# All bias rows moved into one rounded high/low table added by short float32r matmuls, with the staging buffers and the remaining bias row laid out again

A Trainium2 kernel in raw Bass, reviewed for correctness before it was run.

## The reference

~~~python
import numpy as np
import jax
import jax.numpy as jnp
def _softmax(x, axis=-1):
    return jax.nn.softmax(x, axis=axis)
def _gelu(x):
    return jax.nn.gelu(x, approximate=True)
def _silu(x):
    return jax.nn.silu(x)
def _sigmoid(x):
    return jax.nn.sigmoid(x)
def _layernorm(x, axis=-1, eps=1e-05):
    m = jnp.mean(x, axis=axis, keepdims=True)
    v = jnp.var(x, axis=axis, keepdims=True)
    return (x - m) / jnp.sqrt(v + eps)
def _scatter_add(tgt, idx, src, axis=0):
    return tgt.at[idx].add(src)
def _segment_sum(src, seg, n):
    return jax.ops.segment_sum(src, seg, n)
kernel_name = 'mk_gnn_resnorm_d2_gnn_r16_7bb477'
def setup_inputs(seed: int=0):
    np.random.seed(seed)
    _w = jnp.asarray
    def _rec_inputs():
        import jax
        import jax.numpy as jnp
        _gk = jax.random.key(seed)
        x = -8.776e-05 + 1 * jax.random.normal(jax.random.fold_in(_gk, 1), (625, 512), jnp.float32)
        src = jax.random.randint(jax.random.fold_in(_gk, 2), (10000,), 0, 625, jnp.int32)
        dst = jax.random.randint(jax.random.fold_in(_gk, 3), (10000,), 0, 625, jnp.int32)
        _o = jnp.argsort(dst, stable=True)
        src = src[_o]
        dst = dst[_o]
        edge_attr_128 = 0.000283511 + 1.00007 * jax.random.normal(jax.random.fold_in(_gk, 11), (10000, 128), jnp.float32)
        edge_type_2 = jax.random.randint(jax.random.fold_in(_gk, 13), (10000,), 0, 2, jnp.int32)
        return (x, src, dst, edge_attr_128, edge_type_2)
    x, src, dst, edge_attr_128, edge_type_2 = _rec_inputs()
    def _L0_gnn_setup():
        import jax, jax.numpy as jnp
        import numpy as np
        N, E = (625, 9375)
        HD, ED = (512, 128)
        BN_EPS = 1e-05
        key = jax.random.key(seed)
        ks = jax.random.split(key, 16)
        s = 0.02
        return {'h': jax.random.normal(ks[0], (N, HD), jnp.float32), 'edge_index': jax.random.randint(ks[1], (2, E), 0, N, jnp.int32), 'edge_attr': jax.random.normal(ks[2], (E, ED), jnp.float32), 'W1': jax.random.normal(ks[3], (HD, HD + ED), jnp.float32) * s, 'b1': jnp.zeros((HD,), jnp.float32), 'W2': jax.random.normal(ks[4], (HD, HD), jnp.float32) * s, 'b2': jnp.zeros((HD,), jnp.float32), 'W_ih': jax.random.normal(ks[5], (3 * HD, HD), jnp.float32) * s, 'W_hh': jax.random.normal(ks[6], (3 * HD, HD), jnp.float32) * s, 'b_ih': jnp.zeros((3 * HD,), jnp.float32), 'b_hh': jnp.zeros((3 * HD,), jnp.float32), 'gamma': jnp.ones((HD,), jnp.float32), 'beta': jnp.zeros((HD,), jnp.float32), 'run_mean': jnp.zeros((HD,), jnp.float32), 'run_var': jnp.ones((HD,), jnp.float32)}
    _L0_gnn_all = _L0_gnn_setup()
    _L0_gnn_in = {k: v for k, v in _L0_gnn_all.items() if k in ('W1', 'b1', 'W2', 'b2', 'W_ih', 'W_hh', 'b_ih', 'b_hh', 'gamma', 'beta', 'run_mean', 'run_var')}
    del _L0_gnn_all
    def _L1_gnn_setup():
        import jax, jax.numpy as jnp
        import numpy as np
        NUM_RELATIONS = 2
        NUM_BASES = 30
        HIDDEN = 512
        N_NODES = 625
        N_EDGES = 10000
        def rgcn_gate_layer(x, row, col, edge_type, basis, att, gate_w, root, bias):
            H = x.shape[1]
            w = jnp.einsum('rb,bio->rio', att, basis)
            x_j = x[col]
            msgs = []
            for r in range(NUM_RELATIONS):
                gate = jax.nn.sigmoid(x_j @ gate_w[r, :, 0])
                msgs.append(gate[:, None] * x_j @ w[r])
            msg = jnp.where((edge_type == 0)[:, None], msgs[0], msgs[1])
            agg = jax.ops.segment_sum(msg, row, num_segments=x.shape[0])
            return agg + x @ root + bias
        key = jax.random.key(seed)
        ks = jax.random.split(key, 16)
        H, R, B = (HIDDEN, NUM_RELATIONS, NUM_BASES)
        bound = 1.0 / np.sqrt(B * H)
        u = lambda k, shape: jax.random.uniform(k, shape, jnp.float32, -bound, bound)
        inp = {'x': jax.random.normal(ks[0], (N_NODES, H), jnp.float32), 'edge_index': jax.random.randint(ks[1], (2, N_EDGES), 0, N_NODES, jnp.int32), 'edge_type': jax.random.randint(ks[2], (N_EDGES,), 0, R, jnp.int32), 'basis1': u(ks[3], (B, H, H)), 'att1': u(ks[4], (R, B)), 'gate_w1': u(ks[5], (R, H, 1)), 'root1': u(ks[6], (H, H)), 'bias1': u(ks[7], (H,)), 'basis2': u(ks[8], (B, H, H)), 'att2': u(ks[9], (R, B)), 'gate_w2': u(ks[10], (R, H, 1)), 'root2': u(ks[11], (H, H)), 'bias2': u(ks[12], (H,))}
        return inp
    _L1_gnn_all = _L1_gnn_setup()
    _L1_gnn_in = {k: v for k, v in _L1_gnn_all.items() if k in ('basis1', 'att1', 'gate_w1', 'root1', 'bias1', 'basis2', 'att2', 'gate_w2', 'root2', 'bias2')}
    del _L1_gnn_all
    return {'x': x, 'src': src, 'dst': dst, 'edge_attr_128': edge_attr_128, 'edge_type_2': edge_type_2, 'L0_gnn_W1': _L0_gnn_in['W1'], 'L0_gnn_b1': _L0_gnn_in['b1'], 'L0_gnn_W2': _L0_gnn_in['W2'], 'L0_gnn_b2': _L0_gnn_in['b2'], 'L0_gnn_W_ih': _L0_gnn_in['W_ih'], 'L0_gnn_W_hh': _L0_gnn_in['W_hh'], 'L0_gnn_b_ih': _L0_gnn_in['b_ih'], 'L0_gnn_b_hh': _L0_gnn_in['b_hh'], 'L0_gnn_gamma': _L0_gnn_in['gamma'], 'L0_gnn_beta': _L0_gnn_in['beta'], 'L0_gnn_run_mean': _L0_gnn_in['run_mean'], 'L0_gnn_run_var': _L0_gnn_in['run_var'], 'L1_gnn_basis1': _L1_gnn_in['basis1'], 'L1_gnn_att1': _L1_gnn_in['att1'], 'L1_gnn_gate_w1': _L1_gnn_in['gate_w1'], 'L1_gnn_root1': _L1_gnn_in['root1'], 'L1_gnn_bias1': _L1_gnn_in['bias1'], 'L1_gnn_basis2': _L1_gnn_in['basis2'], 'L1_gnn_att2': _L1_gnn_in['att2'], 'L1_gnn_gate_w2': _L1_gnn_in['gate_w2'], 'L1_gnn_root2': _L1_gnn_in['root2'], 'L1_gnn_bias2': _L1_gnn_in['bias2']}
def reference(x, src, dst, edge_attr_128, edge_type_2, L0_gnn_W1, L0_gnn_b1, L0_gnn_W2, L0_gnn_b2, L0_gnn_W_ih, L0_gnn_W_hh, L0_gnn_b_ih, L0_gnn_b_hh, L0_gnn_gamma, L0_gnn_beta, L0_gnn_run_mean, L0_gnn_run_var, L1_gnn_basis1, L1_gnn_att1, L1_gnn_gate_w1, L1_gnn_root1, L1_gnn_bias1, L1_gnn_basis2, L1_gnn_att2, L1_gnn_gate_w2, L1_gnn_root2, L1_gnn_bias2):
    import jax
    import jax.numpy as jnp
    def _L0_gnn_ref(h, edge_index, edge_attr, W1, b1, W2, b2, W_ih, W_hh, b_ih, b_hh, gamma, beta, run_mean, run_var):
        import jax, jax.numpy as jnp
        import numpy as np
        N, E = (625, 9375)
        HD, ED = (512, 128)
        BN_EPS = 1e-05
        src, dst = (edge_index[0], edge_index[1])
        m_in = jnp.concatenate([h[src], edge_attr], axis=1)
        m = jax.nn.relu(m_in @ W1.T + b1) @ W2.T + b2
        agg = jax.ops.segment_sum(m, dst, num_segments=h.shape[0])
        gi = agg @ W_ih.T + b_ih
        gh = h @ W_hh.T + b_hh
        i_r, i_z, i_n = jnp.split(gi, 3, axis=1)
        h_r, h_z, h_n = jnp.split(gh, 3, axis=1)
        r = jax.nn.sigmoid(i_r + h_r)
        z = jax.nn.sigmoid(i_z + h_z)
        n = jnp.tanh(i_n + r * h_n)
        h_new = (1.0 - z) * n + z * h
        bn = gamma * (h_new - run_mean) * jax.lax.rsqrt(run_var + BN_EPS) + beta
        return h + bn
    def _L1_gnn_ref(x, edge_index, edge_type, basis1, att1, gate_w1, root1, bias1, basis2, att2, gate_w2, root2, bias2):
        import jax, jax.numpy as jnp
        import numpy as np
        NUM_RELATIONS = 2
        NUM_BASES = 30
        HIDDEN = 512
        N_NODES = 625
        N_EDGES = 10000
        def rgcn_gate_layer(x, row, col, edge_type, basis, att, gate_w, root, bias):
            H = x.shape[1]
            w = jnp.einsum('rb,bio->rio', att, basis)
            x_j = x[col]
            msgs = []
            for r in range(NUM_RELATIONS):
                gate = jax.nn.sigmoid(x_j @ gate_w[r, :, 0])
                msgs.append(gate[:, None] * x_j @ w[r])
            msg = jnp.where((edge_type == 0)[:, None], msgs[0], msgs[1])
            agg = jax.ops.segment_sum(msg, row, num_segments=x.shape[0])
            return agg + x @ root + bias
        row, col = (edge_index[0], edge_index[1])
        h = jax.nn.relu(rgcn_gate_layer(x, row, col, edge_type, basis1, att1, gate_w1, root1, bias1))
        out = rgcn_gate_layer(h, row, col, edge_type, basis2, att2, gate_w2, root2, bias2)
        return out
    edge_index = jnp.stack([src, dst])
    x = _layernorm(x + _L0_gnn_ref(x, edge_index, edge_attr_128, L0_gnn_W1, L0_gnn_b1, L0_gnn_W2, L0_gnn_b2, L0_gnn_W_ih, L0_gnn_W_hh, L0_gnn_b_ih, L0_gnn_b_hh, L0_gnn_gamma, L0_gnn_beta, L0_gnn_run_mean, L0_gnn_run_var), axis=-1)
    x = _layernorm(x + _L1_gnn_ref(x, edge_index, edge_type_2, L1_gnn_basis1, L1_gnn_att1, L1_gnn_gate_w1, L1_gnn_root1, L1_gnn_bias1, L1_gnn_basis2, L1_gnn_att2, L1_gnn_gate_w2, L1_gnn_root2, L1_gnn_bias2), axis=-1)
    return x
_drawn_inputs = setup_inputs
def setup_inputs(seed=0):
    import zlib
    import numpy as np
    out = dict(_drawn_inputs(seed))
    spreads = {'L0_gnn_b1': (0.0, 0.1),
     'L0_gnn_b2': (0.0, 0.1),
     'L0_gnn_b_ih': (0.0, 0.436),
     'L0_gnn_b_hh': (0.0, 0.635),
     'L0_gnn_gamma': (1.0, 0.2),
     'L0_gnn_beta': (0.0, 0.1),
     'L0_gnn_run_mean': (0.0, 0.1),
     'L0_gnn_run_var': (1.0, 0.6)}
    factors = {'L1_gnn_basis1': 8.0,
     'L1_gnn_att1': 8.0,
     'L1_gnn_gate_w1': 8.0,
     'L1_gnn_root1': 8.0,
     'L1_gnn_bias1': 8.0,
     'L1_gnn_basis2': 8.0,
     'L1_gnn_att2': 8.0,
     'L1_gnn_gate_w2': 8.0,
     'L1_gnn_root2': 7.264,
     'L1_gnn_bias2': 8.0}
    for name, (base, spread) in spreads.items():
        noise = np.random.default_rng([zlib.crc32(name.encode()), seed]).standard_normal(out[name].shape)
        drawn = base * np.exp(spread * noise) if base else spread * noise
        out[name] = jnp.asarray(drawn.astype(out[name].dtype))
    for name, factor in factors.items():
        out[name] = (out[name] * factor).astype(out[name].dtype)
    return out
~~~

## The kernel before

This version passed the check below.

Parts that the change does not touch are left out, as marked.

~~~python
from contextlib import ExitStack
import numpy as np
import concourse.bass as bass
from concourse import mybir
from concourse.alu_op_type import AluOpType as ALU
ACT = mybir.ActivationFunctionType
AX = mybir.AxisListType
F32 = mybir.dt.float32
F32R = mybir.dt.float32r
F16 = mybir.dt.float16
BF16 = mybir.dt.bfloat16
I32 = mybir.dt.int32
P = 128
N = 625
NT = 5
NP = NT * P
E = 10000
ET = 80
H = 512
KT = H // P
ED = 128
BASES = 30
REL = 2
UNIT = 4
UNITS = ET // UNIT
TURN = 4
TURNS = UNITS // TURN
EA_BANKS = (5, 7, 6, 6)
QTR = 4
BK = BASES * QTR
CONSTS = 8
WT = H // (QTR * 16)
HALF = NP // 2
RN = REL * NP
EXACT = 4096
GPACK = 32
PACK = 8
BN_EPS = 1e-5
LN_EPS = 1e-5
SLOTS = 2
def plan_jobs():
    jobs = [(("RT", n), "AV"[n % 2]) for n in range(NT)]
    jobs += [(("cnt", 0), "V"), (("cnt", 1), "V")]
    jobs += [(("agg", o, h), "AV"[h]) for o in range(KT) for h in range(2)]
    composed = [(("w", layer, tile), "A") for layer in range(2) for tile in range(WT)]
    jobs.insert(NT + 2, composed.pop(0))
    def source(layer, n):
# ... lines 48 to 81 left out
def gnn_kernel(nc, t):
    jobs = Jobs()
    ctx = ExitStack()
    with ctx:
        def sb(name, shape, dt=F32):
            return ctx.enter_context(nc.sbuf_tensor(name, shape, dt))
        def sem(name):
            return ctx.enter_context(nc.semaphore(name))
        x_sb = sb("x_sb", [P, NT, H])
        xT = sb("xT", [P, KT, NP])
        x1 = sb("x1", [P, NT, H])
        with nc.sbuf_tensor("CT", [P, NT, RN], F32) as CT:
            pass
        CT_r = sb("CT_r", [P, NT, RN], F32R)
        basis = sb("basis", [BK, SLOTS, QTR, 2, H])
        R = sb("R", [P, NT * H])
        RT = sb("RT", [P, KT, NP])
        W2T = sb("W2T", [P, KT, H])
        bn = sb("bn", [P, 2, H])
        ev = sb("ev", [P, 2, H])
        with nc.sbuf_tensor("X", [P, 14 * 1024], F32) as X:
            pass
        with (nc.sbuf_tensor("x_kept", [P, 4608], F32),
              nc.sbuf_tensor("rhi", [P, 2, UNIT, H], F32R) as rhi,
              nc.sbuf_tensor("rlo", [P, 2, UNIT, H], F32R) as rlo,
              nc.sbuf_tensor("oh", [P, 2, UNIT, P], F32R) as oh):
# ... lines 108 to 113 left out
        bn_rows = w_0[:, 0]
        work = X[:, 12032:14032]
        iota = sb("iota", [P, RN], F16)
        ident = sb("ident", [P, P])
        esrc = sb("esrc", [P, ET], I32)
        edst = sb("edst", [P, ET], I32)
        etyp = sb("etyp", [P, ET], I32)
        dstf = sb("dstf", [P, ET])
        keyf = sb("keyf", [P, ET])
        srcf = sb("srcf", [P, ET])
        drow = sb("drow", [ET, P], I32)
        span = sb("span", [ET, 2])
        tab = work[0:1, 0:3 * NT * ET].rearrange("p (q j t) -> p q j t", q=3, j=NT)
        has = work[0:1, 1200:1600].rearrange("p (j t) -> p j t", j=NT)
        has2 = work[0:1, 1600:2000].rearrange("p (j t) -> p j t", j=NT)
        sprow = sb("sprow", [1, 2, ET])
        uspan = sb("uspan", [1, 3, UNITS])
        winf = sb("winf", [1, UNITS + 1])
        winp = sb("winp", [1, 3, UNITS])
        wins = sb("wins", [1, UNITS], I32)
        gspf = sb("gspf", [1, 4, NT])
        flagf = sb("flagf", [1, 1])
        flag = sb("flag", [1, 1], I32)
        gspan = sb("gspan", [1, 3, NT], I32)
        rows = ev[0:1].rearrange("p s n -> p (s n)")
        gbias = W2T[0:2].rearrange("p k n -> p (k n)")[:, 0:3 * H]
        rbias = bn[0:1]
        ones = sb("ones", [2, P])
        pick = sb("pick", [2, P])
        zer = RT[:, 0, 0:H // 2].bitcast(BF16)
        cnt = sb("cnt", [P, NT])
        cntrow = iota[0:1, :].bitcast(F32)
        maskc = sb("maskc", [BK, QTR])
        att = sb("att", [BK, 2, REL])
        sel = sb("sel", [BK, 2, 4, 32])
        gw = sb("gw", [P, 2, KT, REL])
        gate = sb("gate", [P, 2, 2 * NT])
        stat = sb("stat", [P, 2, 6])
# ... lines 152 to 154 left out
        ps = ctx.enter_context(nc.psum_tensor("ps", [P, 8, 512], F32))
        flat = ps[:].rearrange("p b n -> p (b n)")
        eaT = X[:, 0:1024].rearrange("p (s n) -> p s n", s=2)
        gat = X[:, 1024:3072].rearrange("p (s n) -> p s n", s=UNIT)
        pre = x1[:, 0:UNIT]
        W1bT = X[:, 4096:4608]
        W1aT = X[:, 4608:6656].rearrange("p (k n) -> p k n", k=KT)
        u_sb = X[:, 6656:9216].rearrange("p (k n) -> p k n", k=NT)
        ohs = X[:, 9216:11776].bitcast(BF16).rearrange("p (s n) -> p s n", s=UNIT)
        ohd = X[:, 11776:12032].bitcast(BF16).rearrange("p (s n) -> p s n", s=UNIT)
        drowf = X[0:ET, 14032:14160]
        WihT = X[:, 0:6144].rearrange("p (k n) -> p k n", k=KT)
        WhhT = X[:, 6144:12288].rearrange("p (k n) -> p k n", k=KT)
# ... lines 168 to 170 left out
        h1 = x_sb
        root = [xT[:, :, 0:H], W2T[:, :, :]]
        idx_in = sem("idx_in")
        span_in = sem("span_in")
        const_in = sem("const_in")
        w1a_in = sem("w1a_in")
        xt_in = [sem(f"xt_in{n}") for n in range(NT)]
        x_in = sem("x_in")
        w1b_in = sem("w1b_in")
        rows_in = sem("rows_in")
        w2_in = sem("w2_in")
        gbias_in = sem("gbias_in")
        rbias_in = sem("rbias_in")
        gru_in = sem("gru_in")
        ea_in = [sem(f"ea_in{i}") for i in range(2)]
        gat_in = [sem(f"gat_in{i}") for i in range(4)]
        basis_in = [sem(f"basis_in{i}") for i in range(SLOTS)]
        root_in = [sem("root_in0"), sem("root_in1")]
        w_in = [sem("w_in0"), sem("w_in1")]
        w_out = [sem("w_out0"), sem("w_out1")]
        u_out = sem("u_out")
        y_out = sem("y_out")
# ... lines 193 to 221 left out
        sd_ready = sem("sd_ready")
        x1_ready = sem("x1_ready")
        cnt_ready = sem("cnt_ready")
        m_hi_ready = sem("m_hi_ready")
# ... lines 226 to 228 left out
        def drained_by(eng, name):
            e, n = jobs.drains[name]
            eng.wait_ge(drained[e], n)
        def full(eng, name):
            eng.wait_ge(bank_full, jobs.at[name] + 1)
        def windows(eng, tile):
            v = eng.value_load(wins[0:1, bass.ds(tile, 1)], min_val=0, max_val=PACK * PACK * (NT + 1) * UNITS)
            first = (v % PACK).with_bounds(min_val=0, max_val=NT - 1)
            end = (v // PACK % PACK).with_bounds(min_val=1, max_val=NT)
# ... lines 238 to 241 left out
            end = (v // GPACK % GPACK).with_bounds(min_val=1, max_val=UNITS)
            return [first, end, v // (GPACK * GPACK)]
        block = ctx.enter_context(nc.Block())
        @block.sync
        def _(sp):
            for a, b in ((drow[:], t["dstrow"]), (tab, t["tab"]), (ident[:], t["ident"])):
                sp.dma_start(a, b).then_inc(span_in, 16)
            for a, b in ((esrc, t["src"]), (edst, t["dst"]), (etyp, t["typ"]), (iota, t["iota"])):
                sp.dma_start(a[:], b).then_inc(idx_in, 16)
            sp.dma_start(rows, t["rows"]).then_inc(rows_in, 16)
            sp.dma_start(W1aT, t["W1aT"]).then_inc(w1a_in, 16)
            for n in range(NT):
                sp.dma_start(xT[:, :, n * P:(n + 1) * P], t["xT"][:, :, n * P:(n + 1) * P]
                             ).then_inc(xt_in[n], 16)
            for a, b in ((pick, t["pick"]), (maskc, t["maskc"]), (att, t["att"]), (gw, t["gw"])):
                sp.dma_start(a[:], b).then_inc(const_in, 16)
            for i, a in enumerate(t["bn"]):
                sp.dma_start(bn_rows[:, i], a.broadcast_to([P, H])).then_inc(const_in, 16)
            sp.dma_start(W1bT, t["W1bT"]).then_inc(w1b_in, 16)
            sp.dma_start(x_sb[:], t["x"]).then_inc(x_in, 16)
            sp.dma_start(W2T[:], t["W2T"]).then_inc(w2_in, 16)
            def load_basis(c):
                layer, tile, half = c // (2 * WT), c // 2 % WT, c % 2
                if c >= SLOTS:
                    old = c - SLOTS
                    if old % 2:
                        full(sp, ("w", old // (2 * WT), old // 2 % WT))
                    else:
                        sp.wait_ge(basis_used, old // 2 + 1)
                src = t["basis"][layer].rearrange(
                    "b (c w g h s) o -> (b c) w g h (s o)", c=QTR, w=WT, g=4, h=2)[:, tile, :, half]
                sp.dma_start(basis[:, c % SLOTS].rearrange("p g s o -> p g (s o)"),
                             src).then_inc(basis_in[c % SLOTS], 16)
# ... lines 275 to 288 left out
            for name, _ in jobs.list:
                if name[0] == "w":
                    _, layer, tile = name
                    for _ in range(2):
                        if nb < 2 * WT * 2:
                            load_basis(nb)
                            nb += 1
                    drained_by(sp, name)
                    sp.dma_start(t["w"][layer][tile], ev[:, tile % 2]).then_inc(w_out[tile % 2], 16)
                    if tile == WT - 1:
                        for s in range(2):
                            sp.wait_ge(w_out[s], 16 * (layer + 1) * WT // 2)
                        if layer == 1:
                            sp.wait_ge(x1_ready, NT)
                        for r in range(REL):
                            for k in range(KT):
                                src = t["w"][layer].rearrange(
                                    "w (g r c s) o -> r c (w g) s o", g=4, r=REL, c=QTR)[r, k]
                                sp.dma_start(w_sb[layer][:, r, k], src).then_inc(w_in[layer], 16)
                if name == ("agg", KT - 1, 1):
                    full(sp, name)
                    sp.dma_start(gbias, t["gbias"]).then_inc(gbias_in, 16)
                if name == ("in", NT - 1):
                    full(sp, name)
                    sp.dma_start(root[0], t["root"][0]).then_inc(root_in[0], 16)
                    sp.dma_start(root[1], t["root"][1]).then_inc(root_in[1], 16)
                    sp.wait_ge(x1_ready, NT)
                    sp.dma_start(rbias, t["rbias"]).then_inc(rbias_in, 16)
            for n in range(NT):
                sp.wait_ge(out_ready, n + 1)
                sp.dma_start(t["out"][n * P:(n + 1) * P, :], h1[:, n]).then_inc(y_out, 16)
            sp.wait_ge(y_out, 16 * NT)
            sp.wait_ge(u_out, 16 * NT)
        @block.gpsimd
        def _(pool):
            pool.wait_ge(idx_in, 64)
            pool.wait_ge(u_out, 16 * NT)
            for e in range(ET):
                pool.wait_ge(pre_ready, e + 1)
                nc.gpsimd.indirect_dma_start(
                    gat[:, e % 4], None, t["u"][:, :],
                    bass.IndirectOffsetOnAxis(ap=esrc[:, e:e + 1], axis=0)).then_inc(gat_in[e % 4], 16)
        @block.scalar
        def _(act):
# ... lines 333 to 343 left out
            act.wait_ge(var_ready, 1)
            nc.scalar.activation(bn[:, 0], bn[:, 1], ACT.Sqrt).then_inc(std_ready, 1)
            with act.Fori(0, UNITS // 2) as it:
                for h in range(2):
# ... lines 348 to 355 left out
            for name, e in jobs.list:
# ... lines 357 to 361 left out
                if e == "A":
# ... lines 363 to 383 left out
                    ins.then_inc(drained["A"], 1)
                if name == ("agg", KT - 1, 1):
                    act.wait_ge(flag_ready, 1)
                    many = act.value_load(flag[0:1, 0:1], min_val=0, max_val=1)
# ... lines 388 to 392 left out
                if kind == "M":
                    _, layer, m, r = name
                    full(act, name)
                    drained_by(act, ("gate", layer, m))
                    if layer == 0:
                        full(act, ("in", NT - 1))
                    else:
                        full(act, ("out", 0, NT - 1))
                    nc.scalar.activation(Mhi[:, m, r], bank, ACT.Copy,
                                         scale=gate[:, layer, 2 * m + r:2 * m + r + 1]).then_inc(m_hi_ready, 1)
                if kind == "in":
# ... lines 404 to 406 left out
                    nc.scalar.activation(sd[:, 0, 0:1], mv[:, 0, 1:2], ACT.Sqrt,
                                         bias=epst[:, 0:1]).then_inc(sd_ready, 1)
                if kind == "out" and name[1] == 1:
                    act.wait_ge(x1_sum, NT + name[2] + 1)
                    nc.scalar.activation(sd[:, 0, 0:1], mv[:, 0, 1:2], ACT.Sqrt,
                                         bias=epst[:, 0:1]).then_inc(sd_ready, 1)
        @block.vector
        def _(dve):
            steps = [0]
            def step(ins):
                steps[0] += 1
                ins.then_inc(dve_step, 1)
                dve.wait_ge(dve_step, steps[0])
            dve.nop().then_inc(hot_ready, UNITS * UNIT)
            dve.nop().then_inc(oh_ready, NT * UNIT)
            dve.memset(ones[:], 1.0)
            dve.memset(epst[:], LN_EPS)
            dve.memset(sel[:], 0.0)
            step(dve.memset(winf[:, 0:1], 0.0))
            dve.memset(zer, 0.0).then_inc(setup_ready, 1)
            dve.wait_ge(span_in, 48)
            step(dve.tensor_scalar(drow[:], drow[:], P.bit_length() - 1, None, ALU.arith_shift_right))
            step(dve.tensor_copy(drowf, drow[:]))
            dve.tensor_reduce(span[:, 0:1], drowf, AX.X, ALU.min)
            dve.tensor_reduce(span[:, 1:2], drowf, AX.X, ALU.max).then_inc(span_ready, 1)
            dve.wait_ge(idx_in, 64)
            dve.tensor_copy(srcf[:], esrc[:])
            dve.tensor_copy(dstf[:], edst[:])
            step(dve.tensor_copy(keyf[:], etyp[:]))
            step(dve.tensor_scalar(keyf[:], keyf[:], 0.0, float(NP), ALU.not_equal, ALU.mult))
            step(dve.tensor_tensor(keyf[:], keyf[:], srcf[:], ALU.add))
            dve.wait_ge(span_row, 1)
            step(dve.tensor_copy(sprow[:, 0:2], ps[0:1, 4, 0:2 * ET].rearrange("p (q t) -> p q t", q=2)))
            by_unit = sprow[:, 0:2].rearrange("p q (u s) -> p q u s", s=UNIT)
            dve.tensor_reduce(uspan[:, 0], by_unit[:, 0], AX.X, ALU.min)
            step(dve.tensor_reduce(uspan[:, 1], by_unit[:, 1], AX.X, ALU.max))
            step(nc.vector.scalar_tensor_tensor(out=uspan[:, 2], in0=uspan[:, 1], scalar=1.0,
                                                in1=uspan[:, 0], op0=ALU.add, op1=ALU.subtract))
            step(dve.tensor_tensor_scan(winf[:, 1:UNITS + 1], uspan[:, 2], uspan[:, 2], 0.0, ALU.add, ALU.bypass))
            dve.tensor_scalar(winp[:, 1], uspan[:, 1], 1.0, None, ALU.add)
            step(dve.tensor_tensor(winp[:, 2], winf[:, 0:UNITS], uspan[:, 0], ALU.subtract))
            step(dve.tensor_scalar(winp[:, 2], winp[:, 2], float(NT), float(PACK), ALU.add, ALU.mult))
            step(dve.tensor_tensor(winp[:, 2], winp[:, 2], winp[:, 1], ALU.add))
            step(dve.tensor_scalar(winp[:, 2], winp[:, 2], float(PACK), None, ALU.mult))
            dve.tensor_tensor(wins[:], winp[:, 2], uspan[:, 0], ALU.add)
            rows_of = [sprow[:, q:q + 1, :].broadcast_to([1, NT, ET]) for q in range(2)]
            dve.tensor_tensor(has, rows_of[0], tab[:, 0], ALU.is_le)
            step(dve.tensor_tensor(has2, rows_of[1], tab[:, 0], ALU.is_ge))
            step(dve.tensor_tensor(has, has, has2, ALU.mult))
            step(dve.tensor_tensor(has2, has, tab[:, 2], ALU.mult))
            dve.tensor_reduce(gspf[:, 0], has2, AX.X, ALU.max)
            step(dve.tensor_tensor(has, has, tab[:, 1], ALU.mult))
            step(dve.tensor_reduce(gspf[:, 1], has, AX.X, ALU.max))
            step(dve.tensor_scalar(gspf[:, 0], gspf[:, 0], -1.0, float(ET), ALU.mult, ALU.add))
            step(dve.tensor_scalar(gspf[:, 0], gspf[:, 0], float(ET - 1), None, ALU.min))
            step(nc.vector.scalar_tensor_tensor(out=gspf[:, 1], in0=gspf[:, 0], scalar=1.0,
                                                in1=gspf[:, 1], op0=ALU.add, op1=ALU.max))
            step(dve.tensor_scalar(gspf[:, 1], gspf[:, 1], float(UNIT - 1), None, ALU.add))
            step(dve.tensor_copy(gspan[:, 0:2], gspf[:, 0:2]))
            step(dve.tensor_scalar(gspan[:, 0:2], gspan[:, 0:2], UNIT.bit_length() - 1, None, ALU.arith_shift_right))
            step(dve.tensor_copy(gspf[:, 0:2], gspan[:, 0:2]))
            step(dve.tensor_tensor(gspf[:, 2], gspf[:, 1], gspf[:, 0], ALU.subtract))
# ... lines 469 to 472 left out
            step(dve.tensor_scalar(gspf[:, 3], gspf[:, 3], float(GPACK), None, ALU.mult))
            dve.tensor_tensor(gspan[:, 2], gspf[:, 3], gspf[:, 0], ALU.add).then_inc(spans_in_sbuf, 1)
            dve.wait_ge(spans_in_sbuf, 1)
            ahead = unit_span(dve, 0)
# ... lines 477 to 487 left out
            dve.nop().then_inc(lo_ready, UNIT)
            dve.wait_ge(const_in, 16 * CONSTS)
            step(dve.tensor_scalar(bn[:, 1], bn_rows[:, 3], BN_EPS, None, ALU.add))
            dve.nop().then_inc(var_ready, 1)
# ... lines 492 to 516 left out
            def one_hots(it, h, j, before):
                if before is None:
                    dve.wait_ge(sums_done, it * TURN + h + 1)
                for s in range(UNIT):
                    if before is not None:
                        dve.wait_ge(oh_free, (j + before) * UNIT + s + 1)
                    dve.tensor_scalar(oh[:, h % 2, s], iota[:, bass.ds(j * P, P)],
                                      dstf[:, bass.ds(it * (TURN * UNIT) + h * UNIT + s, 1)], None,
                                      ALU.is_equal).then_inc(oh_ready, 1)
            def unit(it, h, bounds, last=False):
                first, end, before = bounds
                one_hots(it, h, first, None)
# ... lines 529 to 538 left out
                return ahead
            def turn(it, last=False):
                bounds = windows(dve, it * TURN)
                for h in range(TURN):
# ... lines 543 to 550 left out
            last.then_inc(cnt_ready, 1)
            def layer_norm(rows_in, rows_out, turn, done):
                dve_bn = dve.bn_stats(stat[:, 0], rows_in)
                step(dve_bn)
# ... lines 555 to 557 left out
                dve.tensor_scalar(rows_out, rows_in, mv[:, 0, 0:1], sd[:, 0, 1:2], ALU.subtract,
                                  ALU.mult).then_inc(done, 1)
            for name, e in jobs.list:
                kind = name[0]
                bank = ps[:, jobs.bank(name)]
                if e == "V":
# ... lines 564 to 570 left out
                    elif kind == "agg":
                        ins = dve.tensor_copy(aggT[:, name[1], HALF:NP], bank[:, 0:HALF])
                    elif kind == "hn":
                        drained_by(dve, ("r", name[1]))
                        ins = dve.tensor_tensor(gru[:, 2], bank, gru[:, 0], ALU.mult)
                    elif kind == "in":
                        drained_by(dve, ("hn", name[1]))
                        ins = dve.tensor_tensor(gru[:, 2], bank, gru[:, 2], ALU.add)
                    elif kind == "M":
                        _, layer, m, r = name
                        dve.wait_ge(m_hi_ready, layer * NT * REL + m * REL + r + 1)
                        ins = nc.vector.scalar_tensor_tensor(
                            out=Mlo[:, m, r], in0=bank, scalar=gate[:, layer, 2 * m + r:2 * m + r + 1],
                            in1=Mhi[:, m, r].bitcast(F32), op0=ALU.mult, op1=ALU.subtract)
                    elif kind == "out":
                        ins = dve.tensor_tensor(h1[:, name[2]], bank, x1[:, name[2]], ALU.add)
                    ins.then_inc(drained["V"], 1)
                if kind == "in":
# ... lines 589 to 593 left out
                    step(dve.tensor_tensor(gru[:, 2], x_sb[:, n], gru[:, 3], ALU.subtract))
                    step(dve.tensor_tensor(gru[:, 2], gru[:, 1], gru[:, 2], ALU.mult))
                    step(dve.tensor_tensor(gru[:, 3], gru[:, 2], gru[:, 3], ALU.add))
                    step(dve.tensor_tensor(gru[:, 2], gru[:, 3], bn[:, 0], ALU.mult))
                    step(dve.tensor_tensor(gru[:, 2], gru[:, 2], bn[:, 1], ALU.add))
                    step(nc.vector.scalar_tensor_tensor(out=gru[:, 3], in0=x_sb[:, n], scalar=2.0,
                                                        in1=gru[:, 2], op0=ALU.mult, op1=ALU.add))
                    layer_norm(gru[:, 3], x1[:, n], n, x1_ready)
                if name == ("cnt", 1):
                    drained_by(dve, name)
                    step(dve.tensor_reduce(flagf[:], cntrow[0:1, 0:NP], AX.X, ALU.max))
                    dve.tensor_scalar(flag[:], flagf[:], float(EXACT), None, ALU.is_gt).then_inc(flag_ready, 1)
                if kind == "out" and name[1] == 1:
                    drained_by(dve, name)
                    layer_norm(h1[:, name[2]], h1[:, name[2]], NT + name[2], out_ready)
        @block.tensor
        def _(pe):
            pe.nop().then_inc(hot_free, UNIT + UNITS * UNIT)
            pe.nop().then_inc(oh_free, UNIT + NT * UNIT)
            pe.wait_ge(rows_in, 16)
            pe.wait_ge(setup_ready, 1)
            pe.wait_ge(span_ready, 1)
            for q in range(2):
                mm = pe.matmul(ps[0:1, 4, q * ET:(q + 1) * ET], span[:, q:q + 1], ident[0:ET, 0:ET],
                               start=True, stop=True)
            mm.then_inc(span_row, 1)
            def source_rows(n):
                pe.wait_ge(w1a_in, 16)
                pe.wait_ge(xt_in[n], 16)
                if n >= 2:
                    pe.wait_ge(u_drained, n - 1)
                bank = ps[:, 6 + n % 2]
                pe.matmul(bank, ones[0:1, :], rows[0:1, 0:H], start=True, stop=False)
                for k in range(KT):
                    mm = pe.matmul(bank, xT[:, k, n * P:(n + 1) * P], W1aT[:, k], start=False,
                                   stop=(k == KT - 1))
                mm.then_inc(u_acc, 1)
            source_rows(0)
            source_rows(1)
            pe.wait_ge(spans_in_sbuf, 1)
            ahead = unit_span(pe, 0)
            for j in range(NT):
# ... lines 636 to 638 left out
                for bank in banks:
                    pe.matmul(bank, zer[:, 0:P], zer[:, 0:bank.shape[1]], start=True, stop=True)
                (first, end, before), ahead = ahead, unit_span(pe, (j + 1) % NT)
                with pe.Fori(first, end) as g:
                    for s in range(UNIT):
                        pe.wait_ge(hot_ready, (g + before) * UNIT + s + 1)
                        for c, bank in enumerate(banks):
                            mm = pe.matmul(bank, ohd[:, s], ohs[:, s, 512 * c:512 * c + bank.shape[1]],
                                           start=False, stop=True, skip_group_check=True)
                        mm.then_inc(hot_free, 1)
                pe.matmul(banks[2], zer[:, 0:P], zer[:, 0:banks[2].shape[1]], start=False, stop=True,
                          skip_group_check=True).then_inc(ct_acc, 1)
                if j + 2 < NT:
                    source_rows(j + 2)
# ... lines 653 to 655 left out
            for n in range(NT):
                pe.matmul(ps[:, n], zer[:, 0:P], zer, start=True, stop=True)
            pe.nop().then_inc(ea_done, 2 * UNIT)
            pe.nop().then_inc(sums_done, 2)
            def attributes(it, h, s):
# ... lines 661 to 663 left out
                pe.matmul(ps[:, EA_BANKS[s]], eaT[:, h % 2, s * P:(s + 1) * P], W1bT,
                          start=True, stop=True).then_inc(ea_done, 1)
            def sums(it, h, span):
                first, end, before = span
# ... lines 668 to 675 left out
                pe.matmul(ps[:, 0, 0:64], zer[:, 0:P], zer[:, 0:64], start=False, stop=True,
                          skip_group_check=True).then_inc(sums_done, 1)
            def unit(it, h):
                attributes(it, h + 1, 0)
# ... lines 680 to 691 left out
            sums(TURNS - 1, TURN - 1, windows(pe, UNITS - 1))
            pe.matmul(ps[:, 7, 0:64], zer[:, 0:P], zer[:, 0:64], start=True, stop=True).then_inc(r_acc, 1)
            nb = 0
            for n, (name, _) in enumerate(jobs.list):
# ... lines 696 to 707 left out
                elif kind == "cnt":
                    pe.wait_ge(cnt_ready, 1)
                    a, b = ((0, 3), (3, NT))[name[1]]
                    for m in range(a, b):
                        mm = pe.matmul(bank[0:1, (m - a) * P:(m - a + 1) * P], cnt[:, m:m + 1], ident[:],
                                       start=True, stop=True)
                elif kind == "agg":
                    _, o, h = name
                    if (o, h) == (0, 0):
                        for q in range(NT):
                            drained_by(pe, ("RT", q))
                        drained_by(pe, ("cnt", 1))
                        pe.wait_ge(w2_in, 16)
                    cols = slice(h * HALF, (h + 1) * HALF)
                    pe.matmul(bank[:, 0:HALF], rows[0:1, H + o * P:H + (o + 1) * P], cntrow[0:1, cols],
                              start=True, stop=False)
                    for k in range(KT):
                        mm = pe.matmul(bank[:, 0:HALF], W2T[:, k, o * P:(o + 1) * P], RT[:, k, cols],
                                       start=False, stop=(k == KT - 1))
                elif kind in ("r", "z", "hn", "in"):
                    m = name[1]
                    if kind == "r" and m == 0:
                        pe.wait_ge(gru_in, 32)
                        pe.wait_ge(gbias_in, 16)
                        drained_by(pe, ("agg", KT - 1, 0))
                        drained_by(pe, ("agg", KT - 1, 1))
                    q = {"r": 0, "z": 1, "hn": 2, "in": 2}[kind]
                    cols = slice(q * H, (q + 1) * H)
                    K = 2 if kind in "rz" else 1
                    if kind == "hn":
                        pe.matmul(bank, pick[:], gbias[:, cols], start=True, stop=False)
                    else:
                        pe.matmul(bank, ones[0:K, :], gbias[0:K, cols], start=True, stop=False)
                    parts = [(aggT, WihT)] * (kind != "hn") + [(xT, WhhT)] * (kind != "in")
                    for i, (a, w) in enumerate(parts):
                        for k in range(KT):
                            mm = pe.matmul(bank, a[:, k, m * P:(m + 1) * P], w[:, k, cols], start=False,
                                           stop=(i == len(parts) - 1 and k == KT - 1))
                elif kind == "w":
                    _, layer, tile = name
                    pe.wait_ge(sel_ready, 1)
                    for half in range(2):
# ... lines 750 to 759 left out
                elif kind == "xT":
                    _, layer, m = name
                    if layer == 0:
                        pe.wait_ge(x1_ready, m + 1)
                        src = x1
                    else:
                        drained_by(pe, ("out", 0, m))
                        src = h1
                    for k in range(KT):
                        mm = pe.transpose(bank[:, k * P:(k + 1) * P], src[:, m, k * P:(k + 1) * P], ident[:])
                elif kind == "gate":
                    _, layer, m = name
                    drained_by(pe, ("xT", layer, m))
                    pe.wait_ge(const_in, 16 * CONSTS)
                    for k in range(KT):
                        mm = pe.matmul(bank[:, 0:REL], RT[:, k, m * P:(m + 1) * P], gw[:, layer, k],
                                       start=(k == 0), stop=(k == KT - 1))
                elif kind == "M":
# ... lines 778 to 780 left out
                        pe.wait_ge(w_in[layer], 16 * REL * KT)
                    for k in range(KT):
                        mm = pe.matmul(bank, RT[:, k, m * P:(m + 1) * P], w_sb[layer][:, r, k],
                                       start=(k == 0), stop=(k == KT - 1))
                elif kind == "out":
                    _, layer, m = name
                    if m == 0:
                        pe.wait_ge(ct_rounded, NT)
                        pe.wait_ge(root_in[layer], 16)
                        pe.wait_ge(rbias_in, 16)
                    pe.matmul(bank, ones[0:1, :], rbias[0:1, layer], start=True, stop=False)
                    for k in range(KT):
                        pe.matmul(bank, RT[:, k, m * P:(m + 1) * P], root[layer][:, k], start=False, stop=False)
                    def sources(counts, dt):
                        for q in range(NT * REL):
                            n, r = q // REL, q % REL
                            if m == 0:
                                drained_by(pe, ("M", layer, n, r))
                            for half in (Mhi, Mlo):
                                last = q == NT * REL - 1 and half is Mlo
                                mm = pe.matmul(bank, counts[:, n, r * NP + m * P:r * NP + (m + 1) * P],
                                               half[:, n, r].bitcast(dt), start=False, stop=last)
                        mm.then_inc(bank_full, 1)
                    with pe.If(many < 1):
# ... lines 805 to 809 left out
def kernel(**inputs):
    import concourse.bacc as bacc
    from concourse.bass_utils import run_bass_kernel_spmd
    a = {k: np.asarray(v) for k, v in inputs.items()}
    f32 = np.float32
    def edge_columns(v, fill):
        return np.ascontiguousarray(np.concatenate([v, np.full(ET * P - E, fill, v.dtype)]).reshape(ET, P).T)
    def k_tiles(m):
        return np.ascontiguousarray(m.reshape(-1, P, m.shape[1]).transpose(1, 0, 2))
    x = np.concatenate([a["x"], np.zeros((NP - N, H), f32)])
    ea = np.concatenate([a["edge_attr_128"], np.zeros((ET * P - E, ED), f32)])
    W1 = a["L0_gnn_W1"]
    arrays = {
        "src": edge_columns(a["src"], NP - 1),
        "dst": edge_columns(a["dst"], NP - 1),
        "dstrow": np.ascontiguousarray(edge_columns(a["dst"], NP - 1).T),
        "tab": np.stack(np.broadcast_arrays(np.arange(NT, dtype=f32)[:, None], np.arange(1, ET + 1, dtype=f32),
                                            np.arange(ET, 0, -1, dtype=f32)))[None],
        "typ": edge_columns(a["edge_type_2"], 0),
        "x": k_tiles(x),
        "xT": k_tiles(x.T),
        "eaT": np.ascontiguousarray(ea.T),
        "W1aT": k_tiles(W1[:, :H].T),
        "W1bT": np.ascontiguousarray(W1[:, H:].T),
        "W2T": k_tiles(a["L0_gnn_W2"].T),
        "WihT": k_tiles(a["L0_gnn_W_ih"].T),
        "WhhT": k_tiles(a["L0_gnn_W_hh"].T),
        "rows": np.concatenate([a["L0_gnn_b1"], a["L0_gnn_b2"]])[None],
        "gbias": np.stack([a["L0_gnn_b_ih"], a["L0_gnn_b_hh"]]),
        "rbias": np.stack([a["L1_gnn_bias1"], a["L1_gnn_bias2"]])[None],
        "gamma": a["L0_gnn_gamma"][None],
        "beta": a["L0_gnn_beta"][None],
        "mean": a["L0_gnn_run_mean"][None],
        "var": a["L0_gnn_run_var"][None],
        "basis1": a["L1_gnn_basis1"],
        "basis2": a["L1_gnn_basis2"],
        "root1": k_tiles(a["L1_gnn_root1"]),
        "root2": k_tiles(a["L1_gnn_root2"]),
        "att": np.ascontiguousarray(np.repeat(np.stack([a["L1_gnn_att1"], a["L1_gnn_att2"]]).transpose(2, 0, 1),
                                              QTR, axis=0)),
        "gw": np.ascontiguousarray(np.stack([a["L1_gnn_gate_w1"], a["L1_gnn_gate_w2"]])[..., 0]
                                   .reshape(2, REL, KT, P).transpose(3, 0, 2, 1)),
        "iota": np.tile(np.arange(RN, dtype=np.float16), (P, 1)),
        "ident": np.eye(P, dtype=f32),
        "pick": np.stack([np.zeros(P, f32), np.ones(P, f32)]),
        "maskc": np.tile(np.eye(QTR, dtype=f32), (BASES, 1)),
    }
    nc = bacc.Bacc("TRN2", target_bir_lowering=False, num_devices=1)
    ins = {f"in_{k}": np.ascontiguousarray(v) for k, v in arrays.items()}
    t = {k[3:]: nc.dram_tensor(k, v.shape, mybir.dt.from_np(v.dtype), kind="ExternalInput").ap()
         for k, v in ins.items()}
    t["basis"] = [t["basis1"], t["basis2"]]
    t["root"] = [t["root1"], t["root2"]]
    t["bn"] = [t["gamma"], t["beta"], t["mean"], t["var"]]
    t["u"] = nc.dram_tensor("u_rows", (NP, H), F32, kind="Internal").ap()
    w = [nc.dram_tensor(f"w_layer{i}", (WT, P, H), F32, kind="Internal").ap() for i in range(2)]
    t["w"] = w
    t["out"] = nc.dram_tensor("out_rows", (NP, H), F32, kind="ExternalOutput").ap()
# ... lines 868 to 871 left out
~~~

## The change

The change replaces the full-precision K=1 and K=2 bias matmuls with float32r ones. One table, `bias`, holds each bias as a rounded row and a remainder row, three groups at partitions 0, 32 and 64, and `picks` selects which rows to add. The table is built once at the start on the Vector engine, from staging areas in `x1` that are idle until the edge loop. This removes the late `gbias` and `rbias` loads. `srcf` and `drow` also move into `x1` to pay for the new space, and only b2 stays as a plain row in `ev`.

~~~diff
--- before.py
+++ after.py
@@ -27,9 +27,9 @@
 TURNS = UNITS // TURN
 EA_BANKS = (5, 7, 6, 6)
 QTR = 4
 BK = BASES * QTR
-CONSTS = 8
+CONSTS = 7
 WT = H // (QTR * 16)
 HALF = NP // 2
 RN = REL * NP
 EXACT = 4096
@@ -119,10 +119,10 @@
         edst = sb("edst", [P, ET], I32)
         etyp = sb("etyp", [P, ET], I32)
         dstf = sb("dstf", [P, ET])
         keyf = sb("keyf", [P, ET])
-        srcf = sb("srcf", [P, ET])
-        drow = sb("drow", [ET, P], I32)
+        srcf = x1[:, 3, P:P + ET]
+        drow = x1[0:ET, 3, 0:P].bitcast(I32)
         span = sb("span", [ET, 2])
         tab = work[0:1, 0:3 * NT * ET].rearrange("p (q j t) -> p q j t", q=3, j=NT)
         has = work[0:1, 1200:1600].rearrange("p (j t) -> p j t", j=NT)
         has2 = work[0:1, 1600:2000].rearrange("p (j t) -> p j t", j=NT)
@@ -134,13 +134,14 @@
         gspf = sb("gspf", [1, 4, NT])
         flagf = sb("flagf", [1, 1])
         flag = sb("flag", [1, 1], I32)
         gspan = sb("gspan", [1, 3, NT], I32)
-        rows = ev[0:1].rearrange("p s n -> p (s n)")
-        gbias = W2T[0:2].rearrange("p k n -> p (k n)")[:, 0:3 * H]
-        rbias = bn[0:1]
-        ones = sb("ones", [2, P])
-        pick = sb("pick", [2, P])
+        rows = ev[0:1, 0]
+        bias = sb("bias", [P, 2, H], F32R)
+        bias_raw = x1[:, 0:2]
+        picks = sb("picks", [P, 2, P], F32R)
+        picks_raw = x1[:, 2, 0:2 * P].rearrange("p (q n) -> p q n", q=2)
+        halves = sb("halves", [P, 2])
         zer = RT[:, 0, 0:H // 2].bitcast(BF16)
         cnt = sb("cnt", [P, NT])
         cntrow = iota[0:1, :].bitcast(F32)
         maskc = sb("maskc", [BK, QTR])
@@ -178,10 +179,10 @@
         x_in = sem("x_in")
         w1b_in = sem("w1b_in")
         rows_in = sem("rows_in")
         w2_in = sem("w2_in")
-        gbias_in = sem("gbias_in")
-        rbias_in = sem("rbias_in")
+        bias_in = sem("bias_in")
+        bias_ready = sem("bias_ready")
         gru_in = sem("gru_in")
         ea_in = [sem(f"ea_in{i}") for i in range(2)]
         gat_in = [sem(f"gat_in{i}") for i in range(4)]
         basis_in = [sem(f"basis_in{i}") for i in range(SLOTS)]
@@ -247,14 +248,16 @@
             for a, b in ((drow[:], t["dstrow"]), (tab, t["tab"]), (ident[:], t["ident"])):
                 sp.dma_start(a, b).then_inc(span_in, 16)
             for a, b in ((esrc, t["src"]), (edst, t["dst"]), (etyp, t["typ"]), (iota, t["iota"])):
                 sp.dma_start(a[:], b).then_inc(idx_in, 16)
+            for a, b in ((bias_raw, t["bias"]), (picks_raw, t["picks"]), (halves[:], t["halves"])):
+                sp.dma_start(a, b).then_inc(bias_in, 16)
             sp.dma_start(rows, t["rows"]).then_inc(rows_in, 16)
             sp.dma_start(W1aT, t["W1aT"]).then_inc(w1a_in, 16)
             for n in range(NT):
                 sp.dma_start(xT[:, :, n * P:(n + 1) * P], t["xT"][:, :, n * P:(n + 1) * P]
                              ).then_inc(xt_in[n], 16)
-            for a, b in ((pick, t["pick"]), (maskc, t["maskc"]), (att, t["att"]), (gw, t["gw"])):
+            for a, b in ((maskc, t["maskc"]), (att, t["att"]), (gw, t["gw"])):
                 sp.dma_start(a[:], b).then_inc(const_in, 16)
             for i, a in enumerate(t["bn"]):
                 sp.dma_start(bn_rows[:, i], a.broadcast_to([P, H])).then_inc(const_in, 16)
             sp.dma_start(W1bT, t["W1bT"]).then_inc(w1b_in, 16)
@@ -304,17 +307,12 @@
                             for k in range(KT):
                                 src = t["w"][layer].rearrange(
                                     "w (g r c s) o -> r c (w g) s o", g=4, r=REL, c=QTR)[r, k]
                                 sp.dma_start(w_sb[layer][:, r, k], src).then_inc(w_in[layer], 16)
-                if name == ("agg", KT - 1, 1):
-                    full(sp, name)
-                    sp.dma_start(gbias, t["gbias"]).then_inc(gbias_in, 16)
                 if name == ("in", NT - 1):
                     full(sp, name)
                     sp.dma_start(root[0], t["root"][0]).then_inc(root_in[0], 16)
                     sp.dma_start(root[1], t["root"][1]).then_inc(root_in[1], 16)
-                    sp.wait_ge(x1_ready, NT)
-                    sp.dma_start(rbias, t["rbias"]).then_inc(rbias_in, 16)
             for n in range(NT):
                 sp.wait_ge(out_ready, n + 1)
                 sp.dma_start(t["out"][n * P:(n + 1) * P, :], h1[:, n]).then_inc(y_out, 16)
             sp.wait_ge(y_out, 16 * NT)
@@ -418,13 +416,18 @@
                 ins.then_inc(dve_step, 1)
                 dve.wait_ge(dve_step, steps[0])
             dve.nop().then_inc(hot_ready, UNITS * UNIT)
             dve.nop().then_inc(oh_ready, NT * UNIT)
-            dve.memset(ones[:], 1.0)
             dve.memset(epst[:], LN_EPS)
             dve.memset(sel[:], 0.0)
             step(dve.memset(winf[:, 0:1], 0.0))
             dve.memset(zer, 0.0).then_inc(setup_ready, 1)
+            dve.wait_ge(bias_in, 48)
+            dve.tensor_copy(picks[:], picks_raw)
+            step(dve.tensor_copy(bias[:], bias_raw))
+            step(dve.tensor_scalar(bias_raw, bias_raw, halves[:, 0:1], None, ALU.mult))
+            nc.vector.scalar_tensor_tensor(out=bias[:], in0=bias[:].bitcast(F32), scalar=halves[:, 1:2],
+                                           in1=bias_raw, op0=ALU.mult, op1=ALU.add).then_inc(bias_ready, 1)
             dve.wait_ge(span_in, 48)
             step(dve.tensor_scalar(drow[:], drow[:], P.bit_length() - 1, None, ALU.arith_shift_right))
             step(dve.tensor_copy(drowf, drow[:]))
             dve.tensor_reduce(span[:, 0:1], drowf, AX.X, ALU.min)
@@ -609,22 +612,25 @@
         @block.tensor
         def _(pe):
             pe.nop().then_inc(hot_free, UNIT + UNITS * UNIT)
             pe.nop().then_inc(oh_free, UNIT + NT * UNIT)
-            pe.wait_ge(rows_in, 16)
+            pe.wait_ge(bias_ready, 1)
             pe.wait_ge(setup_ready, 1)
             pe.wait_ge(span_ready, 1)
             for q in range(2):
                 mm = pe.matmul(ps[0:1, 4, q * ET:(q + 1) * ET], span[:, q:q + 1], ident[0:ET, 0:ET],
                                start=True, stop=True)
             mm.then_inc(span_row, 1)
+            def add_bias(bank, which, part, terms=4, pick=0):
+                at = slice(32 * part, 32 * part + terms)
+                pe.matmul(bank, picks[at, pick], bias[at, which], start=True, stop=False)
             def source_rows(n):
                 pe.wait_ge(w1a_in, 16)
                 pe.wait_ge(xt_in[n], 16)
                 if n >= 2:
                     pe.wait_ge(u_drained, n - 1)
                 bank = ps[:, 6 + n % 2]
-                pe.matmul(bank, ones[0:1, :], rows[0:1, 0:H], start=True, stop=False)
+                add_bias(bank, 1, 0, 2)
                 for k in range(KT):
                     mm = pe.matmul(bank, xT[:, k, n * P:(n + 1) * P], W1aT[:, k], start=False,
                                    stop=(k == KT - 1))
                 mm.then_inc(u_acc, 1)
@@ -716,29 +722,28 @@
                     if (o, h) == (0, 0):
                         for q in range(NT):
                             drained_by(pe, ("RT", q))
                         drained_by(pe, ("cnt", 1))
+                        pe.wait_ge(rows_in, 16)
                         pe.wait_ge(w2_in, 16)
                     cols = slice(h * HALF, (h + 1) * HALF)
-                    pe.matmul(bank[:, 0:HALF], rows[0:1, H + o * P:H + (o + 1) * P], cntrow[0:1, cols],
+                    pe.matmul(bank[:, 0:HALF], rows[0:1, o * P:(o + 1) * P], cntrow[0:1, cols],
                               start=True, stop=False)
                     for k in range(KT):
                         mm = pe.matmul(bank[:, 0:HALF], W2T[:, k, o * P:(o + 1) * P], RT[:, k, cols],
                                        start=False, stop=(k == KT - 1))
                 elif kind in ("r", "z", "hn", "in"):
                     m = name[1]
                     if kind == "r" and m == 0:
                         pe.wait_ge(gru_in, 32)
-                        pe.wait_ge(gbias_in, 16)
                         drained_by(pe, ("agg", KT - 1, 0))
                         drained_by(pe, ("agg", KT - 1, 1))
                     q = {"r": 0, "z": 1, "hn": 2, "in": 2}[kind]
                     cols = slice(q * H, (q + 1) * H)
-                    K = 2 if kind in "rz" else 1
                     if kind == "hn":
-                        pe.matmul(bank, pick[:], gbias[:, cols], start=True, stop=False)
+                        add_bias(bank, 0, q, pick=1)
                     else:
-                        pe.matmul(bank, ones[0:K, :], gbias[0:K, cols], start=True, stop=False)
+                        add_bias(bank, 0, q, 4 if kind in "rz" else 2)
                     parts = [(aggT, WihT)] * (kind != "hn") + [(xT, WhhT)] * (kind != "in")
                     for i, (a, w) in enumerate(parts):
                         for k in range(KT):
                             mm = pe.matmul(bank, a[:, k, m * P:(m + 1) * P], w[:, k, cols], start=False,
@@ -786,10 +791,9 @@
                     _, layer, m = name
                     if m == 0:
                         pe.wait_ge(ct_rounded, NT)
                         pe.wait_ge(root_in[layer], 16)
-                        pe.wait_ge(rbias_in, 16)
-                    pe.matmul(bank, ones[0:1, :], rbias[0:1, layer], start=True, stop=False)
+                    add_bias(bank, 1, 1 + layer, 2)
                     for k in range(KT):
                         pe.matmul(bank, RT[:, k, m * P:(m + 1) * P], root[layer][:, k], start=False, stop=False)
                     def sources(counts, dt):
                         for q in range(NT * REL):
@@ -818,9 +822,18 @@
         return np.ascontiguousarray(m.reshape(-1, P, m.shape[1]).transpose(1, 0, 2))
     x = np.concatenate([a["x"], np.zeros((NP - N, H), f32)])
     ea = np.concatenate([a["edge_attr_128"], np.zeros((ET * P - E, ED), f32)])
     W1 = a["L0_gnn_W1"]
+    bias = np.zeros((P, 2, H), f32)
+    for part in range(3):
+        bias[32 * part:32 * part + 2, 0] = a["L0_gnn_b_ih"][part * H:(part + 1) * H]
+        bias[32 * part + 2:32 * part + 4, 0] = a["L0_gnn_b_hh"][part * H:(part + 1) * H]
+        bias[32 * part:32 * part + 2, 1] = a[("L0_gnn_b1", "L1_gnn_bias1", "L1_gnn_bias2")[part]]
+    odd = np.arange(P)[:, None] % 2
     arrays = {
+        "bias": bias,
+        "halves": np.concatenate([odd, 1 - 2 * odd], axis=1).astype(f32),
+        "picks": np.stack([np.ones((P, P), f32), np.tile((np.arange(P)[:, None] % 4 > 1).astype(f32), (1, P))], axis=1),
         "src": edge_columns(a["src"], NP - 1),
         "dst": edge_columns(a["dst"], NP - 1),
         "dstrow": np.ascontiguousarray(edge_columns(a["dst"], NP - 1).T),
         "tab": np.stack(np.broadcast_arrays(np.arange(NT, dtype=f32)[:, None], np.arange(1, ET + 1, dtype=f32),
@@ -833,11 +846,9 @@
         "W1bT": np.ascontiguousarray(W1[:, H:].T),
         "W2T": k_tiles(a["L0_gnn_W2"].T),
         "WihT": k_tiles(a["L0_gnn_W_ih"].T),
         "WhhT": k_tiles(a["L0_gnn_W_hh"].T),
-        "rows": np.concatenate([a["L0_gnn_b1"], a["L0_gnn_b2"]])[None],
-        "gbias": np.stack([a["L0_gnn_b_ih"], a["L0_gnn_b_hh"]]),
-        "rbias": np.stack([a["L1_gnn_bias1"], a["L1_gnn_bias2"]])[None],
+        "rows": a["L0_gnn_b2"][None],
         "gamma": a["L0_gnn_gamma"][None],
         "beta": a["L0_gnn_beta"][None],
         "mean": a["L0_gnn_run_mean"][None],
         "var": a["L0_gnn_run_var"][None],
@@ -850,9 +861,8 @@
         "gw": np.ascontiguousarray(np.stack([a["L1_gnn_gate_w1"], a["L1_gnn_gate_w2"]])[..., 0]
                                    .reshape(2, REL, KT, P).transpose(3, 0, 2, 1)),
         "iota": np.tile(np.arange(RN, dtype=np.float16), (P, 1)),
         "ident": np.eye(P, dtype=f32),
-        "pick": np.stack([np.zeros(P, f32), np.ones(P, f32)]),
         "maskc": np.tile(np.eye(QTR, dtype=f32), (BASES, 1)),
     }
     nc = bacc.Bacc("TRN2", target_bir_lowering=False, num_devices=1)
     ins = {f"in_{k}": np.ascontiguousarray(v) for k, v in arrays.items()}
~~~

## The check

The check is the build for the chip, then a run in the instruction-level simulator with its race detector on. The run must end, and the outputs must be finite and agree with the reference within bounds. The ways it can end:

A. it passes
B. a data race: two accesses to the same memory (SBUF, PSUM or DRAM) that nothing orders, a PSUM bank conflict among them
C. a semaphore race: a wait that different increments can meet, or an increment or clear that is not ordered with a wait and can change what the wait sees
D. deadlock or hang: instructions wait on each other for ever, whether the build finds the cycle, the simulator stops, or the run times out
E. NaN or inf turns up in an output or on the way
F. wrong values: finite, but they differ from the reference by more than the check allows
G. a read of memory that was never written or still holds another tile's data, or an access out of bounds
H. the build refuses the kernel: no space, an operand or instruction that the hardware rules do not allow, or a check of the builder such as low-precision accumulation
I. the chip stops the program with an error

## The review, before the run

**`ev` and `rows` (least trusted).** Before, `rows` spanned both slots of `ev[0:1]`: b1 in slot 0 and b2 in slot 1, read as `rows[0:1, H + o * P:...]`. Now `rows = ev[0:1, 0]`, so b2 sits in slot 0.

The other user of `ev` is the composed-weight job. The store `sp.dma_start(t["w"][layer][tile], ev[:, tile % 2])` after `drained_by(sp, name)` shows that job's drain writes slot `tile % 2`, on ACT.

The job order comes from `plan_jobs`. Five RT jobs take indices 0–4 and two cnt jobs take 5–6. Then `jobs.insert(NT + 2, composed.pop(0))` puts ("w", 0, 0) at index 7, ahead of all eight agg jobs at 8–15. Tile 0 drains into slot 0, all 128 partitions.

In the old layout this was harmless, because slot 0 held b1 and `source_rows` had finished with it. Slot 1 is first overwritten by tile 1, which was left to a later place in the list.

Now ACT's write of `ev[:, 0]` needs only the full bank of job 7. PE goes on to agg (0,0), which reads `rows[0:1, o * P:(o + 1) * P]` from the same bytes. The visible waits there are the RT drains, cnt 1, `rows_in` and `w2_in`.
- RT 4 is ACT's third drain and the w job is its fourth, so those waits do not cover it.
- Reuse of eight banks would tie job 8 to job 0, not to job 7.
- ACT has no visible reason to wait for the agg reads.

So the read and the write are unordered. If ACT wins, b2 is replaced by composed weights, so the values would be wrong too.

**The `rows` DMA.** PE used to wait `rows_in` before anything else. The wait now stands at agg (0,0), after job 7 in PE order. ACT's write of slot 0 is therefore not ordered by `rows_in` after the DMA that fills row 0 of that slot. This may be a second unordered pair on the same bytes.

**Bias build, safe.** Three DMAs give 48, matching `dve.wait_ge(bias_in, 48)`. Even rows compute hi·1 + 0, and odd rows compute −hi + raw, the remainder. Dependent operations are stepped, and `bias_ready` is on the last write. PE waits for it first, and the earlier `picks` copy is covered by in-order completion.

**Bias layout, safe.** Groups 0, 32, 64 hold r, z, n in plane 0 and b1, bias1, bias2 in plane 1. r and z take four terms. `in` takes two, which is b_ih. `hn` uses pick 1, rows with index mod 4 above 1, which is b_hh.

**Matmul form, probably safe.** Operands start at partitions 0, 32 or 64, both are float32r, N=512 and M=128. The out groups already mixed float32 and float32r in one accumulation. Short float32r row tiles away from partition 0 are new here, so a small build risk remains.

**Staging in `x1`, safe.** Slots 0–1, slot 2 columns 0–255, and slot 3 columns 0–127 and 128–207 are disjoint. `pre` is only needed in the edge loop, after the prologue that reads them.

**Removed loads, safe.** `bn` and `W2T` no longer carry biases. Layer 1 weight loads keep their own `x1_ready` wait. `root[1]` still follows the last `in` job.

**Counts, safe.** `CONSTS` is 7: three tables plus four normalisation rows. The number of semaphores does not change.

**Space.** The table adds 4096 + 1024 + 8 bytes and the change frees 1856, so about 3.3 KB more per partition. With `w_0` taken as its own allocation, an estimate gives about 212.5 KB against about 212,800 usable bytes. This is tight, and moving `srcf` and `drow` looks sized for it.

**Numerics.** High plus low keeps the bias close to full precision.

Chances: A 4%, B 83%, C 1%, D 1%, E 1%, F 5%, G 1%, H 4%, I 0%.

Forecast: B

## The result

The version failed with a data race.

~~~text
RaceCondition: Single-core race (core 0)
WRITE(ev) without proper synchronization with prior op READ(ev) which is PE instruction #680, but this WRITE is only synchronized with PE instructions through #674.
Prior Instruction I-3648 :  PE Matmult wait:S[dve_drained]>=1 out=[dt.float32@ps_set+512:[[4096, 128], [1, 320]]] in=[dt.float32@iota_set+320:[[640, 1], [1, 320]], dt.float32@ev_set:[[1024, 1], [1, 128]]] start_tensor_calc=True stop_tensor_calc=False tile_size=(32, 128) tile_position=(0, 0) 
Current Instruction I-661 : ACT TensorCopy wait:S[bank_full]>=8 out=[dt.float32@ev_set:[[1024, 128], [1, 512]]] in=[dt.float32@ps_set+3584:[[4096, 128], [1, 512]]]  update:S[act_drained]++1
~~~

## The repair

A later version passed the same check. Against the failing version:

~~~diff
--- before.py
+++ after.py
@@ -129,19 +129,19 @@
         sprow = sb("sprow", [1, 2, ET])
         uspan = sb("uspan", [1, 3, UNITS])
         winf = sb("winf", [1, UNITS + 1])
         winp = sb("winp", [1, 3, UNITS])
         wins = sb("wins", [1, UNITS], I32)
         gspf = sb("gspf", [1, 4, NT])
         flagf = sb("flagf", [1, 1])
         flag = sb("flag", [1, 1], I32)
         gspan = sb("gspan", [1, 3, NT], I32)
-        rows = ev[0:1, 0]
+        rows = ev[0:1, 1]
         bias = sb("bias", [P, 2, H], F32R)
         bias_raw = x1[:, 0:2]
         picks = sb("picks", [P, 2, P], F32R)
         picks_raw = x1[:, 2, 0:2 * P].rearrange("p (q n) -> p q n", q=2)
         halves = sb("halves", [P, 2])
         zer = RT[:, 0, 0:H // 2].bitcast(BF16)
         cnt = sb("cnt", [P, NT])
         cntrow = iota[0:1, :].bitcast(F32)
         maskc = sb("maskc", [BK, QTR])
~~~

## Why

The change packs b2 alone into the row tile: `rows = ev[0:1, 0]`. Before, `rows` covered both slots of `ev`, b1 in slot 0 and b2 in slot 1, and the agg jobs read `rows[0:1, H + o * P:H + (o + 1) * P]`. Now they read `rows[0:1, o * P:(o + 1) * P]`, which lies in slot 0.

Slot 0 has another user. The composed-weight job of tile 0 drains there, as `ev[:, tile % 2]` in the store shows. `jobs.insert(NT + 2, composed.pop(0))` puts that job at index 7, after five RT and two cnt jobs and before the eight agg jobs at 8 to 15.

The tool message fits this order.
- The write is an ACT copy from `ps_set+3584`, which is 3584 / 512 = bank 7. It waits for `bank_full` to reach 8, that is, job 7. Its output starts at `ev` offset 0 and covers 128 partitions by 512 columns, so it is slot 0.
- The read takes `ev` offset 0, 128 columns, so o = 0. It also takes `iota_set+320`, the second half of `cntrow`, so h = 1. Its output is bank 1, at `ps_set+512`. That is job 9, the bias matmul of agg (0,1).
- An agg job has one bias matmul and KT = 4 more. If job 7 ends at PE #674, agg (0,0) takes #675 to #679 and #680 is the first of agg (0,1). This numbering is a count that fits, not something the tool states.

So ACT waits only for job 7 to fill its bank, and nothing makes it wait for later PE reads of the same bytes. The tool found the write unordered with #680.

The arithmetic goes further. The read carries `S[dve_drained]>=1`: job 9 in bank 1 waits for the drain of job 1, so banks are reused after eight jobs. By the same rotation job 15, agg (3,1), waits for the drain of job 7, and that drain is the copy into `ev`. If the `rows` DMA landed before that copy, its bias matmul would then read composed weights in place of b2 however ACT and PE are timed. No run went that far.

The repair is one line: `rows = ev[0:1, 1]`. Slot 1 is first overwritten by tile 1, whose job comes later in the list. ACT waits for that job's full bank, and PE does its jobs in order, so all agg bias reads are then finished. The `rows_in` wait stands before those reads, so the DMA into the row is ordered before that write too. The DMA source still has 512 values, and the index `o * P` stays right. This cures the overlap and does not merely silence the check: the bytes are no longer shared while b2 is live. The later version passed.

A wait on ACT for the agg jobs before it drains job 7 would be no cure. By the bank rotation agg (3,1) needs that drain first, so a wait for all eight would deadlock (not run).

The rounded table, `picks`, the staging in `x1` and the removed loads have nothing to do with this fault; the repair leaves them alone.

Two things stay open. The tool named one pair, so it is not shown whether the `rows` DMA against the same ACT write was a second race. Nor is it shown why the tool named #680 and not the equally exposed read in agg (0,0). The exact place of tile 1 in the job list is in lines left out; what vouches for it is that the version before, which also kept b2 in slot 1, and the later version both passed.

## On a chip

It would do harm: the architecture overview of the Trainium skill says that engines run in parallel and are ordered only through semaphores, so ACT can replace b2 with composed weights while agg jobs still need it. By the bank rotation read from the code and the message, the last agg job would read the replaced values every time that the `rows` DMA landed before the copy, giving wrong sums with no error. No chip run is shown.

## The review in hindsight

The review named the fault and the letter. The deciding step was to ask who else writes the slot that b2 moved into, and then to place the writer in the job list: "jobs.insert(NT + 2, composed.pop(0))" puts ("w", 0, 0) at index 7, ahead of all eight agg jobs. It then closed off the waits one by one, noting that the w job is ACT's fourth drain while the RT waits cover three.

One step stopped short: "Reuse of eight banks would tie job 8 to job 0, not to job 7." Carried on to job 15, the same rotation ties it to job 7, in the harmful direction: the last agg bias matmul must wait for the overwrite. "If ACT wins, b2 is replaced" therefore treats as a matter of timing between ACT and PE what is certain for that job once the `rows` DMA has landed before the copy. The letter would still be B, since the run stopped at the race.

The second suspicion, the `rows` DMA against the same write, was neither confirmed nor refuted by the message. The points called safe are borne out by the repaired version, which keeps them and passes.

## What to carry to other kernels

When a small tensor is moved within a buffer that another job also uses, list the writers of the new place and their position in the job order; the old place may have been safe only because its first overwrite came late. A drain that waits for its own bank to be full is, by that wait, ordered after earlier matmuls only, not after later ones that still read the drain's destination. Follow the bank rotation through the whole run of readers: one that must wait for the drain comes after the overwrite whatever the timing.
